# A change to a kernel

A Trainium2 kernel in raw Bass. Each change is traced through the code before it is run; then its result is given, and at the end why.

## The inputs

The reference program's inputs, by name, type and shape:

~~~text
x: float32 [4, 512, 512]
itok_BxS_13_99985: int32 [4, 512]
ctx_2048: float32 [4, 512, 512]
g_xattn: float32 [1]
g_ffn: float32 [1]
L0_ffn_input_ids: int32 [4, 256]
L0_ffn_gate_w: float32 [16, 512]
L0_ffn_gate_b: float32 [16]
L0_ffn_W1: float32 [16, 352, 512]
L0_ffn_W3: float32 [16, 352, 512]
L0_ffn_W2: float32 [16, 512, 352]
L0_ffn_Ws1: float32 [352, 512]
L0_ffn_Ws3: float32 [352, 512]
L0_ffn_Ws2: float32 [512, 352]
~~~

## The kernel

This version passes the check below. Parts that the changes do not touch are left out, as marked.

~~~python
import numpy as np
import concourse.bass as bass
from concourse import mybir
from contextlib import ExitStack
F32 = mybir.dt.float32
F32R = mybir.dt.float32r
BF16 = mybir.dt.bfloat16
I32 = mybir.dt.int32
ALU = mybir.AluOpType
ACT = mybir.ActivationFunctionType
AX = mybir.AxisListType
P = 128
TOK, D = 2048, 512
KD = D // P
NJ = TOK // P
E1, VOCAB1 = 4, 25000
NT = NJ + E1 - 1
E2, CAP = 16, 256
I_MLP = 352
NI = 3
IP = NI * P
LOG0 = I_MLP - 2 * P
TB = 4
NB = NJ // TB
BT = TB * P
NA = CAP // P
# ... lines 27 to 35 stand in the diff
def constants():
# ... lines 37 to 42 stand in the diff
    c[:, C_TOKJ:C_TOKJ + NJ] = np.arange(NJ)[None, :]
    c[:, C_KEEP:C_KEEP + E2 * NJ] = (np.arange(E2 * NJ) % NJ != 0)[None, :]
    c[:, C_EM:C_EM + E2] = np.arange(E2) - E2
    c[:, C_SPARE:C_SPARE + NQ] = np.arange(P)[:, None] + P * (np.arange(NQ) % NA)[None, :]
    return c
def gated_layer(nc, x, ids, ctx_t, gates, w13, w2, gate_b, const, out):
    stack = ExitStack()
    with stack:
        def sb(name, shape, dt=F32):
            return stack.enter_context(nc.sbuf_tensor(name, shape, dt))
        def sem(name):
            return stack.enter_context(nc.semaphore(name))
        xh = nc.dram_tensor("xh", (TOK, 2 * D), F32).ap()
        xh_rows = xh.rearrange("t (h d) -> (t h) d", h=2)
        xh_tiles = xh.rearrange("(p j) d -> j p d", j=NJ)
        out_tiles = out[0:TOK, :].rearrange("(p j) d -> j p d", j=NJ)
        PC = KD * IP
        assert PC == NI * D
        SW = 3 * PC
        CX = E1 * KD * D
# ... lines 63 to 66 left out
        ctx_hi, ctx_lo = arena[:, 0:CX], arena[:, CX:2 * CX]
        hT = [arena[:, 2 * CX + n * KD * P:2 * CX + (n + 1) * KD * P] for n in range(2)]
        gT = [arena[:, 2 * CX + (2 + n) * KD * P:2 * CX + (3 + n) * KD * P] for n in range(2)]
        bl0 = sb("bl0", [P, 2 * KD * BT], F32R)
        BLK = 2 * KD * BT
# ... lines 72 to 74 left out
        def halves(ap, n):
            v = ap.rearrange("p (h k n) -> p h k n", h=2, k=KD)
# ... lines 77 to 80 left out
                 for ap in (arena[:, A_H01:A_H01 + 4 * BT], bl0[:, BLK // 2:BLK])]
        def hidden_of(b, c, m):
            return hid2[:, b, m, :] if c == 2 else hid01[b % 2][:, m, c * BT:(c + 1) * BT]
        gl = halves(bl0[:, 0:BLK // 2], CAP)
        hid = arena[:, A_H2:A_H2 + 4 * NI * CAP].rearrange("p (r m n) -> p r m n", r=2, m=2)
        raw = sb("raw", [P, 3, PC])
# ... lines 87 to 92 stand in the diff
        tg = sb("tg", [P, 2])
# ... lines 94 to 103 stand in the diff
        w_slot = sb("w_slot", [P, NQ])
        cur = sb("cur", [P, 8], I32)
        front = sb("front", [P, 4, D])
        xa, h = front[:, 0:2, :], front[:, 2:4, :]
        xb = sb("xb", [P, 2, D])
        s_sb = sb("s_sb", [P, NI * CAP])
        gu = sb("gu", [P, NI * CAP])
        xh_sb = sb("xh_sb", [P, 2, 2 * D])
        stats = sb("stats", [P, 2, 6])
        mv = sb("mv", [P, 2, 2])
        nwt = sb("nwt", [P, 5, 2])
        ht = sb("ht", [P, 4, D])
        ys = sb("ys", [P, 2, D])
# ... lines 117 to 122 stand in the diff
                 log_sb[:, :].bitcast(BF16).rearrange("p (b n) -> p b n", b=NJ)]
        q_w = [qhot[:, (2 + 3 * k) * NJ * NQ:(5 + 3 * k) * NJ * NQ].rearrange("p (b n) -> p b n", b=NJ) for k in range(2)]
        def bank(name):
            return stack.enter_context(nc.psum_tensor(name, [P, 512], F32))
# ... lines 127 to 133 stand in the diff
        ctx_here = [sem(f"ctx_here{n}") for n in range(E1)]
        ctx_hi_done, ctx_lo_done = sem("ctx_hi_done"), sem("ctx_lo_done")
        tg_ready = sem("tg_ready")
        zeroed = sem("zeroed")
        spare_sent = sem("spare_sent")
        chain = sem("chain")
        r1_tot, r1_pre, r1_hot, r1_src, r1_idx = (sem(f"r1_{n}") for n in ("tot", "pre", "hot", "src", "idx"))
# ... lines 141 to 147 stand in the diff
        h_ready, hT_ps, hT_hi, hT_lo = (sem(n) for n in ("h_ready", "hT_ps", "hT_hi", "hT_lo"))
        p_ps, s_ready, gu_ready = (sem(n) for n in ("p_ps", "s_ready", "gu_ready"))
        gT_ps, gT_hi, gT_lo = (sem(n) for n in ("gT_ps", "gT_hi", "gT_lo"))
        y_ps, x1_ready, xh_ready = sem("y_ps"), sem("x1_ready"), sem("xh_ready")
        ht_here = [sem(f"ht_here{n}") for n in range(4)]
        x1_here = [sem(f"x1_here{n}") for n in range(2)]
        bT_ps, bT_hi, bT_lo = sem("bT_ps"), sem("bT_hi"), sem("bT_lo")
        gate_ps, up_ps, silu_ready, hid_ready, hid_hi, hid_lo = (
            sem(n) for n in ("gate_ps", "up_ps", "silu_ready", "hid_ready", "hid_hi", "hid_lo"))
        log_copied, log_ps, log_ready = sem("log_copied"), sem("log_ps"), sem("log_ready")
        y2_ps, y2_copied, o_ready = sem("y2_ps"), sem("y2_copied"), sem("o_ready")
        out_sent = [sem(f"out_sent{n}") for n in range(2)]
        soft_in, soft = sem("soft_in"), sem("soft")
        g_idx, add_idx = sem("g_idx"), sem("add_idx")
        g_here = [sem(f"g_here{n}") for n in range(4)]
        g_ps, g_hi, g_lo = sem("g_ps"), sem("g_hi"), sem("g_lo")
        up3_ps, silu3, hid3, hid3_hi, hid3_lo = (sem(n) for n in ("up3_ps", "silu3", "hid3", "hid3_hi", "hid3_lo"))
        y3_ps, y3_ready = sem("y3_ps"), sem("y3_ready")
        added = [sem(f"added{n}") for n in range(2)]
        EARLY = 2 * TB
        block = stack.enter_context(nc.Block())
        def as_f32(ap):
            return ap.bitcast(F32)
        def landed(q, par):
            return 8 * q + 8 * (2 - par)
# ... lines 173 to 178 stand in the diff
            with eng.Fori(0, (LOOP1 - LOOP0) // 2) as i:
                step(eng.snap(i * 2 + LOOP0), LOOP0 % 2, None)
                step(eng.snap(i * 2 + (LOOP0 + 1)), (LOOP0 + 1) % 2, None)
            for t in range(LOOP1, LAST):
                step(t, t % 2, t)
        def have(known, k):
            return known is None or 0 <= known + k < NT
        def had(known, k):
            return known is None or (known > FIRST and 0 <= known - 1 + k < NT)
        def stage3(eng, step):
            for e in range(3):
                step(e, e % 2, e)
            with eng.Fori(0, E2 // 2 - 3) as i:
                step(eng.snap(i * 2 + 3), 1, None)
                step(eng.snap(i * 2 + 4), 0, None)
            for e in range(E2 - 3, E2):
                step(e, e % 2, e)
        def ctx_raw(e):
            if e < 2:
                return raw_flat[:, e * KD * D:(e + 1) * KD * D]
            return (ht if e == 2 else xh_sb)[:, :, :].rearrange("p a d -> p (a d)")
        def piece(ap, c):
            return ap[:, c * PC:(c + 1) * PC]
        @block.sync
        def _(sp):
            def load(s, c, known=True):
                if not (known and isinstance(s, int) and s == 0):
# ... lines 206 to 217 stand in the diff
            sp.wait_ge(ctx_lo_done, E1)
            for c in range(3):
                load(0, c)
            for n in range(2):
                last = NT - 1 - (NT - 1 - n) % 2
                sp.wait_ge(xh_sent[n], landed(last, n))
            def load_ht(j):
                if j >= 4:
                    sp.wait_ge(bT_ps, j - 3)
                sp.dma_start(ht[:, j % 4, :], xh_tiles[j, :, D:2 * D]).then_inc(ht_here[j % 4], 16)
# ... lines 228 to 233 left out
            def store(j):
                sp.wait_ge(o_ready, j + 1)
                sp.dma_start(out_tiles[j, :, :], xh_sb[:, j % 2, 0:D]).then_inc(out_sent[j % 2], 16)
            for j in range(NJ):
                if j >= 2:
                    sp.wait_ge(o_ready, j - 1)
                sp.dma_start(xb[:, j % 2, :], xh_tiles[j, :, 0:D]).then_inc(x1_here[j % 2], 16)
# ... lines 241 to 247 left out
            with sp.Fori(2, E2 - 1) as s:
                load(sp.snap(s + 1), 1)
                load(s, 2)
                load(sp.snap(s + 2), 0)
            load(E2, 1)
            load(E2 - 1, 2)
            load(E2, 2)
            for a in range(NA):
                sp.wait_ge(added[a], 16 * E2)
        @block.gpsimd
        def _(pool):
            pool.memset(zeros[:, :], 0.0).then_inc(zeroed, 1)
            def index(n, table, q, col, done, count):
                pool.tensor_copy(cur[:, n:n + 1], table[:, bass.ds(q, 1), col]).then_inc(done, 1)
# ... lines 262 to 304 stand in the diff
                pool.wait_ge(y2_copied, j + 1)
                if j >= 2:
                    pool.wait_ge(out_sent[r], landed(j - 2, r))
                pool.tensor_tensor(xh_sb[:, r, 0:D], ys[:, r, :], xb[:, r, :], ALU.add).then_inc(o_ready, 1)
            for j in range(EARLY):
                base(j)
            def gather(e, r, free):
                for a in range(NA):
# ... lines 313 to 315 left out
                    i = index(n, idx2, e * NA + a, 0, g_idx, e * NA + a + 1)
                    pool.indirect_dma_start(ht[:, n, :], None, xh_rows, i).then_inc(g_here[n], 16)
# ... lines 318 to 332 left out
            for r in range(2):
                pool.wait_ge(out_sent[r], landed(NJ - 2 + r, r))
# ... lines 335 to 338 left out
            with pool.Fori(0, E2 // 2 - 3) as i:
                gather(pool.snap(i * 2 + 5), 1, True)
                add(pool.snap(i * 2 + 1), False)
                gather(pool.snap(i * 2 + 6), 0, True)
                add(pool.snap(i * 2 + 2), False)
            gather(E2 - 1, 1, True)
            for e in range(E2 - 5, E2):
# ... lines 346 to 353 stand in the diff
                act.activation(ctx_hi[:, e * KD * D:(e + 1) * KD * D], ctx_raw(e), ACT.Copy).then_inc(ctx_hi_done, 1)
            def norm(dst, src, col, done):
                act.activation(dst, src, ACT.Identity, scale=nwt[:, 3, col:col + 1],
                               bias=nwt[:, 4, col:col + 1]).then_inc(done, 1)
            def step(t, par, known):
                if have(known, -1):
                    act.wait_ge(gT_ps, t)
                    act.activation(gT[0], psT[1][:, :], ACT.Copy).then_inc(gT_hi, 1)
                if have(known, 0):
                    act.wait_ge(p_ps, t + 1)
                    if had(known, 0):
                        act.wait_ge(gu_ready, t)
                    act.activation(s_sb[:, 0:D], psG[0][:, :], ACT.Silu).then_inc(s_ready, 1)
                if have(known, 1):
                    act.wait_ge(hT_ps, t + 2)
                    act.activation(hT[0], psT[0][:, :], ACT.Copy).then_inc(hT_hi, 1)
                act.wait_ge(norm_ready, t + 3)
# ... lines 371 to 377 stand in the diff
            def split(s, c, r):
                act.wait_ge(raw_here[c], 16 * s + 16)
                act.activation(piece(SLOT[r][0], c), raw[:, c, :], ACT.Copy).then_inc(w_hi[c], 1)
            for c in range(3):
                split(0, c, 0)
            def transposed(j):
                act.wait_ge(bT_ps, j + 1)
                act.activation(bl[j // TB][0][:, :, (j % TB) * P:(j % TB + 1) * P], chunks(psT[j % 2][:, :]),
                               ACT.Copy).then_inc(bT_hi, 1)
            def silu(n):
# ... lines 388 to 392 left out
                if c == 2:
# ... lines 394 to 397 left out
                    act.activation(log_sb[:, :], psG[2 * (n % 2)][:, :], ACT.Copy).then_inc(log_copied, 1)
            def high(n):
# ... lines 400 to 405 left out
                act.activation(hidden_of(b, c, 0), gu[:, 0:BT], ACT.Copy).then_inc(hid_hi, 1)
# ... lines 407 to 409 left out
            def rows(j):
# ... lines 411 to 413 left out
                act.activation(ys[:, j % 2, :], psY[j % 2][:, :], ACT.Copy, scale=tg[:, 1:2]).then_inc(y2_copied, 1)
# ... lines 415 to 437 left out
            def gathered(e):
                for a in range(NA):
                    act.wait_ge(g_ps, e * NA + a + 1)
                    act.activation(gl[0][:, :, a * P:(a + 1) * P], chunks(psT[a][:, :]), ACT.Copy).then_inc(g_hi, 1)
            def rows3(e, first):
                if first:
                    act.wait_ge(r2_w, 1)
                for a in range(NA):
# ... lines 446 to 448 left out
                    act.activation(ys[:, a, :], psY[a][:, :], ACT.Copy,
                                   scale=w_slot[:, bass.ds(e * NA + a, 1)]).then_inc(y3_ready, 1)
            def step(e, r, known):
                more = known is None or known + 1 < E2
                def silu(c):
                    act.wait_ge(up3_ps, e * NI + c + 1)
                    if known != 0 and c == 0:
                        act.wait_ge(hid3, e * NI)
                    act.activation(s_sb[:, c * CAP:(c + 1) * CAP], psG[c][:, 0:CAP], ACT.Silu).then_inc(silu3, 1)
                def high(c):
                    act.wait_ge(hid3, e * NI + c + 1)
                    if known != 0 and c == 0:
                        act.wait_ge(y3_ps, e * NA - NA)
                    act.activation(hid[:, r, 0, c * CAP:(c + 1) * CAP], gu[:, c * CAP:(c + 1) * CAP],
                                   ACT.Copy).then_inc(hid3_hi, 1)
                if more:
                    split(e + 2, 1, r)
                silu(0)
                if known != 0:
                    act.wait_ge(y3_ps, e * NA - NA)
                split(e + 1, 2, 1 - r)
                high(0)
                silu(1)
                high(1)
                silu(2)
                if more:
                    gathered(e + 1)
                high(2)
                if known is None or known + 3 <= E2:
                    split(e + 3, 0, 1 - r)
                if known is None or known > 0:
                    rows3(e - 1, known == 1)
# ... lines 481 to 484 left out
            stage3(act, step)
            rows3(E2 - 1, False)
        @block.vector
        def _(dve):
            links = [0]
            def link(ins):
                links[0] += 1
                ins.then_inc(chain, 1)
                dve.wait_ge(chain, links[0])
            def S(n, w=1):
                return small[:, n * NJ:(n + w) * NJ]
            def SI(n, w=1):
                return small_i[:, n * NJ:(n + w) * NJ]
            def over(ap, n):
                return ap.unsqueeze(2).to_broadcast([P, ap.shape[1], n])
            def along(ap, n):
                return ap.unsqueeze(1).to_broadcast([P, n, ap.shape[1]])
            def low_ctx(e):
# ... lines 503 to 508 stand in the diff
                link(dve.tensor_scalar(S(e), S(0), float(VOCAB1 // E1 * e), None, ALU.is_ge))
# ... lines 510 to 560 stand in the diff
                                             ALU.mult, ALU.add).then_inc(x1_ready, 1)
                def low_h():
                    dve.wait_ge(hT_hi, t + 2)
                    dve.tensor_tensor(hT[1], psT[0][:, :], as_f32(hT[0]), ALU.subtract).then_inc(hT_lo, 1)
                def gate():
                    dve.wait_ge(s_ready, t + 1)
# ... lines 567 to 574 stand in the diff
                def low_g():
# ... lines 576 to 593 stand in the diff
                    dve.wait_ge(stats_done, NORMS(k, known))
# ... lines 595 to 601 stand in the diff
                    base = (NORMS(k, known) - 1) * NEWTON
                    n = [0]
                    def nw(ins):
                        n[0] += 1
                        ins.then_inc(newton, 1)
                        dve.wait_ge(newton, base + n[0])
                    V, Y, T, R, B = (nwt[:, m, cs] for m in range(5))
                    nw(dve.tensor_scalar(V, mv[:, cs, 1], EPS, 0.5, ALU.add, ALU.mult))
                    nw(dve.tensor_scalar(Y.bitcast(I32), V.bitcast(I32), -0.5, float(0x5f3759df - (1 << 22) - (1 << 31)),
                                         ALU.mult, ALU.add))
                    for m in range(3):
                        nw(dve.tensor_tensor(T, V, Y, ALU.mult))
                        nw(dve.tensor_tensor(T, T, Y, ALU.mult))
                        if m == 2:
                            if had(known, 2):
                                dve.wait_ge(h_ready, t + 2)
# ... lines 618 to 631 stand in the diff
                dve.tensor_tensor(piece(SLOT[r][1], c), raw[:, c, :], as_f32(piece(SLOT[r][0], c)),
                                  ALU.subtract).then_inc(w_lo[c], 1)
            for c in range(3):
                split(0, c, 0)
            def transposed(j):
                dve.wait_ge(bT_hi, j + 1)
                hi, lo = bl[j // TB]
                s = slice((j % TB) * P, (j % TB + 1) * P)
                dve.tensor_tensor(lo[:, :, s], chunks(psT[j % 2][:, :]), as_f32(hi[:, :, s]),
                                  ALU.subtract).then_inc(bT_lo, 1)
            def gate(n):
# ... lines 643 to 647 left out
                dve.tensor_tensor(gu[:, 0:BT], s_sb[:, 0:BT], psG[2 * (n % 2) + 1][:, :], ALU.mult).then_inc(hid_ready, 1)
            def low(n):
                b, c = SEQ[n]
                dve.wait_ge(hid_hi, n + 1)
                dve.tensor_tensor(hidden_of(b, c, 1), gu[:, 0:BT], as_f32(hidden_of(b, c, 0)),
                                  ALU.subtract).then_inc(hid_lo, 1)
# ... lines 654 to 669 left out
            B = [x_[:, :, :] for x_ in big]
            L = logits[:, :, :]
            dve.wait_ge(log_ready, NB)
            dve.scalar_tensor_tensor(B[0], L, -1.0, L, ALU.mult, ALU.max).then_inc(soft_in, 1)
            dve.wait_ge(soft, 1)
            dve.tensor_scalar(B[2], B[1], 1.0, None, ALU.add).then_inc(soft_in, 1)
# ... lines 676 to 684 left out
            dve.tensor_tensor(B[3], B[6], B[4], ALU.add).then_inc(soft_in, 1)
            dve.wait_ge(soft, 3)
            hidden(N_OF[0, 0])
            dve.wait_ge(in_bias, 16)
# ... lines 689 to 738 left out
            dve.scalar_tensor_tensor(idx2[:, :, 1], U[3], float(PAD), U[2], ALU.add, ALU.add).then_inc(r2_idx, 1)
# ... lines 740 to 763 left out
            def gathered(e):
                for a in range(NA):
                    dve.wait_ge(g_hi, e * NA + a + 1)
                    s = slice(a * P, (a + 1) * P)
                    dve.tensor_tensor(gl[1][:, :, s], chunks(psT[a][:, :]), as_f32(gl[0][:, :, s]),
                                      ALU.subtract).then_inc(g_lo, 1)
            def step(e, r, known):
                more = known is None or known + 1 < E2
                def gate(c):
                    s = slice(c * CAP, (c + 1) * CAP)
                    dve.wait_ge(silu3, e * NI + c + 1)
                    if known != 0 and c == 0:
                        dve.wait_ge(hid3_lo, e * NI)
                    dve.tensor_tensor(gu[:, s], s_sb[:, s], psG[c][:, CAP:2 * CAP], ALU.mult).then_inc(hid3, 1)
                def low(c):
                    s = slice(c * CAP, (c + 1) * CAP)
                    dve.wait_ge(hid3_hi, e * NI + c + 1)
                    dve.tensor_tensor(hid[:, r, 1, s], gu[:, s], as_f32(hid[:, r, 0, s]), ALU.subtract).then_inc(hid3_lo, 1)
                if more:
                    split(e + 2, 1, r)
                gate(0)
                split(e + 1, 2, 1 - r)
                low(0)
                gate(1)
                low(1)
                gate(2)
                if more:
                    gathered(e + 1)
                low(2)
                if known is None or known + 3 <= E2:
                    split(e + 3, 0, 1 - r)
                if known == 0:
                    dve.wait_ge(r2_wsrc, 1)
                    link(dve.tensor_copy(U[0], psG[3][:, 0:NQ]))
                    link(dve.tensor_tensor(U[1], psG[3][:, NQ:2 * NQ], U[0], ALU.add))
                    dve.tensor_tensor(w_slot[:, :], psG[3][:, 2 * NQ:3 * NQ], U[1], ALU.add).then_inc(r2_w, 1)
# ... lines 800 to 805 left out
            stage3(dve, step)
        @block.tensor
        def _(pe):
            def product(ps, left, right, n, total):
                for m, (a, b) in enumerate(((0, 0), (0, 1), (1, 0))):
                    ins = pe.matmul(ps, left[a], right[b], start=n == 0 and m == 0, stop=n == total - 1 and m == 2)
                return ins
            def transpose4(ps, src):
                for k in range(KD):
                    ins = pe.transpose(ps[:, k * P:(k + 1) * P], src[:, k * P:(k + 1) * P], ident)
# ... lines 816 to 828 stand in the diff
            def ctx(w, k):
                return [c[:, bass.ds(w * (KD * D) + k * D, D)] for c in (ctx_hi, ctx_lo)]
            def step(t, par, known):
                if have(known, 0):
                    w = weights(t)
                    pe.wait_ge(ctx_lo_done, pe.snap(w + 1))
                if have(known, -1):
                    pe.wait_ge(gu_ready, t)
                    transpose4(psT[1], gu[:, 0:D]).then_inc(gT_ps, 1)
                if have(known, 0):
                    pe.wait_ge(hT_lo, t + 1)
                    for k in range(KD):
                        s = slice(k * P, (k + 1) * P)
                        ins = product(psG[0][:, :], [hT[0][:, s], hT[1][:, s]], ctx(w, k), k, KD)
                    ins.then_inc(p_ps, 1)
                if have(known, 1):
                    pe.wait_ge(h_ready, t + 2)
                    transpose4(psT[0], h[:, (par + 1) % 2, :]).then_inc(hT_ps, 1)
                if have(known, -1):
                    v = weights(t - 1)
                    pe.wait_ge(gT_lo, t)
                    if have(known, -2):
                        pe.wait_ge(x1_ready, t - 1)
                    for k in range(KD):
                        s = slice(k * P, (k + 1) * P)
                        ins = product(psY[0][:, :], [gT[0][:, s], gT[1][:, s]], ctx(v, k), k, KD)
                    ins.then_inc(y_ps, 1)
            stage1(pe, step)
            def transposed(j):
# ... lines 858 to 860 left out
                else:
                    pe.wait_ge(gT_lo, NT)
                transpose4(psT[j % 2], ht[:, j % 4, :]).then_inc(bT_ps, 1)
            def up(n, between):
# ... lines 865 to 870 left out
                for m in range(2):
                    pe.wait_ge(w_lo[m], 1)
                    for k in range(KD):
                        o = k * IP + c * P
                        left = [piece(s, m)[:, o:o + P] for s in SLOT[0]]
                        ins = product(psG[2 * (n % 2) + m][:, :], left, [part[:, k, :] for part in bl[b]], k, KD)
                    ins.then_inc((gate_ps, up_ps)[m], 1)
# ... lines 878 to 888 left out
            def down(j):
# ... lines 890 to 897 left out
                for c in range(NI):
# ... lines 899 to 901 left out
                    ins = product(psY[j % 2][:, :], left, right, c, NI)
                ins.then_inc(y2_ps, 1)
            def to_slots(k, ps, q, ready, n):
                pe.wait_ge(ready, k + 1)
                for j in range(NJ):
                    ins = pe.matmul(ps[:, 0:n], onehot[k][:, j, :], q[k][:, j, :],
# ... lines 908 to 918 left out
            for b in range(NB):
# ... lines 920 to 922 left out
                if b:
                    down(TB * (b - 1))
                    down(TB * (b - 1) + 1)
                    if b == 1:
                        pe.wait_ge(r2_tot, 1)
                        pe.matmul(psT[0][:, 0:E2], tri, small[:, 4 * NJ:5 * NJ], start=True, stop=True).then_inc(r2_pre, 1)
                    if b == 2:
                        to_slots(1, psT[1], q_tok, r2_hot, 2 * NQ).then_inc(r2_src, 1)
# ... lines 931 to 933 left out
            def gathered(e, r, first):
                for a in range(NA):
                    n = 2 * r + a
                    pe.wait_ge(g_here[n], landed(e, r))
# ... lines 938 to 940 left out
            def down3(e, r, first):
                pe.wait_ge(hid3_lo, (e + 1) * NI)
                pe.wait_ge(w_lo[2], e + 2)
                for a in range(NA):
                    if not first:
                        pe.wait_ge(y3_ready, (e - 1) * NA + a + 1)
                    for c in range(NI):
# ... lines 948 to 950 left out
                        ins = product(psY[a][:, :], left, right, c, NI)
                    ins.then_inc(y3_ps, 1)
            def step(e, r, known):
                pe.wait_ge(g_lo, (e + 1) * NA)
                for m in range(2):
                    pe.wait_ge(w_lo[m], e + 2)
                for c in range(NI):
                    if known != 0:
                        pe.wait_ge(hid3, (e - 1) * NI + c + 1)
                    for m in range(2):
                        for k in range(KD):
                            o = k * IP + c * P
                            left = [piece(s, m)[:, o:o + P] for s in SLOT[1 - r]]
                            ins = product(psG[c][:, m * CAP:(m + 1) * CAP], left,
                                          [part[:, k, :] for part in gl], k, KD)
                    ins.then_inc(up3_ps, 1)
                if known is None or known + 1 < E2:
                    gathered(e + 1, 1 - r, False)
                if known == 0:
                    to_slots(0, psG[3], q_w, r2_whot, 3 * NQ)
                    to_slots(1, psG[3], q_w, r2_whot, 3 * NQ).then_inc(r2_wsrc, 1)
                if known is None or known > 0:
                    down3(e - 1, r, known == 1)
# ... lines 974 to 980 left out
def S12(small):
    return small[:, 12 * NJ:13 * NJ]
# ... lines 983 to 1016 left out
~~~

## The check

Each version is built for the chip and then run in the instruction-level simulator with its race detector on. The run must end, and the outputs must be finite and agree with the reference within bounds. A version can fail by a data race, a semaphore race, a deadlock, NaN or inf, wrong values, a read of memory that it has not written, or a refusal by the build. The simulator fills memory that was never written with NaN and refuses most reads of bytes that still belong to an earlier tile.

## Change 1, to the kernel above

~~~diff
--- before.py
+++ after.py
@@ -27,9 +27,10 @@
 NQ = E2 * NA
 EPS = 1e-5
 PAD = TOK
-C_ID, C_TRI, C_ONE, C_IOTA = 0, P, 2 * P, 3 * P
+C_TRI, C_LOW, C_ONE, C_IOTA = 0, P, 2 * P, 3 * P
 C_TOKP, C_TOKJ = 4 * P, 4 * P + NJ
-C_KEEP = C_TOKJ + NJ
+C_ID = C_TOKJ + NJ
+C_KEEP = C_ID + P
 C_EM = C_KEEP + E2 * NJ
 C_SPARE = C_EM + E2
 C_END = C_SPARE + NQ
@@ -37,6 +38,7 @@
     c = np.zeros((P, C_END), np.float32)
     c[:, C_ID:C_ID + P] = np.eye(P)
     c[:, C_TRI:C_TRI + P] = np.triu(np.ones((P, P)), 1)
+    c[:, C_LOW:C_LOW + P] = np.tril(np.ones((P, P)), -1)
     c[:, C_ONE:C_ONE + P] = 1.0
     c[:, C_IOTA:C_IOTA + P] = np.arange(P)[None, :]
     c[:, C_TOKP:C_TOKP + NJ] = NJ * np.arange(P)[:, None] - PAD
@@ -87,6 +89,7 @@
         raw_flat = raw[:, :, :].rearrange("p a b -> p (a b)")
         cst = sb("cst", [P, C_END])
         ident, tri, ones = cst[:, C_ID:C_ID + P], cst[:, C_TRI:C_TRI + P], cst[:, C_ONE:C_ONE + P]
+        low_tri = cst[:, C_LOW:C_LOW + P]
         iota = cst[:, C_IOTA:C_IOTA + P]
         tok_part = [cst[:, c:c + NJ] for c in (C_TOKP, C_TOKJ)]
         gate_in = sb("gate_in", [P, 2])
@@ -94,10 +97,12 @@
         tok_i = sb("tok_i", [P, NJ], I32)
         bias_b = sb("bias_b", [P, E2])
         small = sb("small", [P, 32 * NJ])
-        big = [sb(f"big{n}", [P, NJ, E2]) for n in range(7)]
+        big_all = sb("big", [P, 7 * NJ * E2])
+        big = [big_all[:, n * NJ * E2:(n + 1) * NJ * E2].rearrange("p (j e) -> p j e", j=NJ) for n in range(7)]
         qhot = sb("qhot", [P, 2 * NJ * 4 * NQ], BF16)
         small_i = sb("small_i", [P, 6 * NJ], I32)
-        cnt_i = sb("cnt_i", [P, 2, E1], I32)
+        digits = sb("digits", [P, P], BF16)
+        lo_digit = sb("lo_digit", [P, NJ], BF16)
         idx1 = sb("idx1", [P, NT, 2], I32)
         tile_e = sb("tile_e", [P, NT], I32)
         idx2 = sb("idx2", [P, NQ, 2], I32)
@@ -117,6 +122,7 @@
         log_sb = sb("log_sb", [P, BT])
         logits = sb("logits", [P, NJ, E2])
         zeros = log_sb
+        onehot1 = big_all[:, 0:NJ * P // 2].bitcast(BF16).rearrange("p (b n) -> p b n", n=P)
         onehot = [front[:, 2 * k:2 * k + 2, :].rearrange("p a d -> p (a d)").bitcast(BF16)
                   .rearrange("p (b n) -> p b n", n=P) for k in range(2)]
         q_tok = [qhot[:, 0:NJ * 2 * NQ].rearrange("p (b n) -> p b n", b=NJ),
@@ -127,7 +133,9 @@
         psT = [bank(f"psT{n}") for n in range(2)]
         psG = [bank(f"psG{n}") for n in range(4)]
         psY = [bank(f"psY{n}") for n in range(2)]
-        in_const, in_ids, in_gates, in_bias = (sem(n) for n in ("in_const", "in_ids", "in_gates", "in_bias"))
+        in_const, in_rest, in_ids, in_gates, in_bias = (
+            sem(n) for n in ("in_const", "in_rest", "in_ids", "in_gates", "in_bias"))
+        digits_ready, tile_ready = sem("digits_ready"), sem("tile_ready")
         raw_here = [sem(f"raw_here{c}") for c in range(3)]
         w_hi = [sem(f"w_hi{c}") for c in range(3)]
         w_lo = [sem(f"w_lo{c}") for c in range(3)]
@@ -141,7 +149,7 @@
         r2_tot, r2_pre, r2_hot, r2_src, r2_idx = (sem(f"r2_{n}") for n in ("tot", "pre", "hot", "src", "idx"))
         r2_whot, r2_wsrc, r2_w = (sem(f"r2_{n}") for n in ("whot", "wsrc", "w"))
         xa_idx, xb_idx, xh_idx = sem("xa_idx"), sem("xb_idx"), sem("xh_idx")
-        xa_here = [sem(f"xa_here{n}") for n in range(2)]
+        xa_here = [sem(f"xa_here{n}") for n in range(4)]
         xb_here = [sem(f"xb_here{n}") for n in range(2)]
         xh_sent = [sem(f"xh_sent{n}") for n in range(2)]
         stats_done, mv_done, newton, norm_ready = (sem(n) for n in ("stats_done", "mv_done", "newton", "norm_ready"))
@@ -173,6 +181,13 @@
         def chunks(ap):
             return ap.rearrange("p (k t) -> p k t", k=KD)
         FIRST, LOOP0, LOOP1, LAST = -2, 5, 17, NT + 2
+        def xa_of(t, par, known):
+            return ys[:, par, :] if known in (0, 1) else xa[:, par, :]
+        def xa_landed(eng, t, par, known):
+            if known is not None and known < 2:
+                eng.wait_ge(xa_here[known + 2], 16)
+            else:
+                eng.wait_ge(xa_here[par], landed(t, par))
         def stage1(eng, step):
             for t in range(FIRST, LOOP0):
                 step(t, t % 2, t)
@@ -206,12 +221,11 @@
                     sp.wait_ge(w_lo[c], s)
                 src = (w13[bass.ds(s, 1), :, c, :] if c < 2 else w2[bass.ds(s, 1), :, :])
                 sp.dma_start(raw[:, c, :], src.rearrange("a p n -> (a p) n")).then_inc(raw_here[c], 16)
-            sp.dma_start(tok_i[:, :], ids).then_inc(in_ids, 16)
-            sp.dma_start(cst[:, :], const).then_inc(in_const, 16)
-            sp.dma_start(gate_in[:, :], gates).then_inc(in_gates, 16)
-            sp.dma_start(bias_b[:, :], gate_b).then_inc(in_bias, 16)
+            sp.dma_start(cst[:, 0:C_ID], const[:, 0:C_ID]).then_inc(in_const, 16)
+            sp.dma_start(cst[:, C_ID:C_END], const[:, C_ID:C_END]).then_inc(in_rest, 16)
             for e in range(E1):
                 sp.dma_start(ctx_raw(e), ctx_t[e, :, :]).then_inc(ctx_here[e], 16)
+            sp.dma_start(bias_b[:, :], gate_b).then_inc(in_bias, 16)
             sp.wait_ge(zeroed, 1)
             for a in range(NA):
                 sp.dma_start(out[TOK + a * P:TOK + (a + 1) * P, :], zeros[:, :]).then_inc(spare_sent, 16)
@@ -262,43 +276,36 @@
                 pool.wait_ge(done, count)
                 pool.nop(nofuse=True)
                 return bass.IndirectOffsetOnAxis(ap=cur[:, n:n + 1], axis=0)
+            def rows_of(t, col):
+                return bass.IndirectOffsetOnAxis(ap=idx1[:, t, col:col + 1], axis=0)
+            def gather_xa(t):
+                if 4 <= t < 6:
+                    pool.wait_ge(h_ready, t - 3)
+                elif t >= 6:
+                    pool.wait_ge(h_ready, t - 1)
+                buf = ys[:, t % 2, :] if t in (2, 3) else xa[:, t % 2, :]
+                pool.indirect_dma_start(buf, None, x, rows_of(t, 0)).then_inc(xa_here[t if t < 4 else t % 2], 16)
+            def gather_xb(t):
+                if t >= 2:
+                    pool.wait_ge(x1_ready, t - 1)
+                pool.indirect_dma_start(xb[:, t % 2, :], None, x, rows_of(t, 0)).then_inc(xb_here[t % 2], 16)
+            def scatter(t):
+                pool.wait_ge(xh_ready, t + 1)
+                pool.indirect_dma_start(xh, rows_of(t, 1), xh_sb[:, t % 2, :], None,
+                                        bounds_check=TOK - 1, oob_is_err=False).then_inc(xh_sent[t % 2], 16)
             pool.wait_ge(r1_idx, 1)
-            for q in range(2):
-                pool.indirect_dma_start(xa[:, q, :], None, x, index(q, idx1, q, 0, xa_idx, q + 1)).then_inc(xa_here[q], 16)
-            def low_ctx(e, part=0, parts=1):
-                pool.wait_ge(ctx_hi_done, e + 1)
-                pool.wait_ge(ctx_lo_done, e)
-                n = KD * D // parts
-                here = slice(part * n, (part + 1) * n)
-                c = slice(e * KD * D + part * n, e * KD * D + (part + 1) * n)
-                i = pool.tensor_tensor(ctx_lo[:, c], ctx_raw(e)[:, here], as_f32(ctx_hi[:, c]), ALU.subtract)
-                if part == parts - 1:
-                    i.then_inc(ctx_lo_done, 1)
-            low_ctx(E1 - 2)
-            def step(t, par, known):
-                if have(known, 0):
-                    if had(known, -1):
-                        pool.wait_ge(x1_ready, t - 1)
-                    i = index(2 + par, idx1, t, 0, xb_idx, t + 1)
-                    pool.indirect_dma_start(xb[:, par, :], None, x, i).then_inc(xb_here[par], 16)
-                if have(known, 4):
-                    pool.wait_ge(h_ready, t + 3)
-                    i = index(par, idx1, t + 4, 0, xa_idx, t + 5)
-                    pool.indirect_dma_start(xa[:, par, :], None, x, i).then_inc(xa_here[par], 16)
-                if have(known, -2):
-                    pool.wait_ge(xh_ready, t - 1)
-                    i = index(4 + par, idx1, t - 2, 1, xh_idx, t - 1)
-                    pool.indirect_dma_start(xh, i, xh_sb[:, par, :], None,
-                                            bounds_check=TOK - 1, oob_is_err=False).then_inc(xh_sent[par], 16)
-            for t in range(FIRST, LOOP0):
-                step(t, t % 2, t)
-                if t in (FIRST, FIRST + 1):
-                    low_ctx(E1 - 1, t - FIRST, 2)
-            with pool.Fori(0, (LOOP1 - LOOP0) // 2 - 1) as i:
-                step(pool.snap(i * 2 + LOOP0), LOOP0 % 2, None)
-                step(pool.snap(i * 2 + (LOOP0 + 1)), (LOOP0 + 1) % 2, None)
-            for t in range(LOOP1 - 2, LAST):
-                step(t, t % 2, t)
+            for t in range(4):
+                gather_xa(t)
+            gather_xb(0)
+            gather_xb(1)
+            gather_xa(4)
+            gather_xa(5)
+            for t in range(2, LAST):
+                if t < NT:
+                    gather_xb(t)
+                if t + 4 < NT:
+                    gather_xa(t + 4)
+                scatter(t - 2)
             def base(j):
                 r = j % 2
                 pool.wait_ge(x1_here[r], landed(j, r))
@@ -346,8 +353,12 @@
                 add(e, False)
         @block.scalar
         def _(act):
+            act.dma_start(tok_i[:, :], ids).then_inc(in_ids, 16)
+            act.dma_start(gate_in[:, :], gates).then_inc(in_gates, 16)
             act.wait_ge(in_gates, 16)
             act.activation(tg[:, :], gate_in[:, :], ACT.Tanh).then_inc(tg_ready, 1)
+            act.wait_ge(in_const, 16)
+            act.activation(digits[:, :], iota, ACT.Copy).then_inc(digits_ready, 1)
             act.activation(s_sb[:, D:D + 2], gate_in[:, :], ACT.Silu)
             for e in range(E1):
                 act.wait_ge(ctx_here[e], 16)
@@ -371,7 +382,7 @@
                 if have(known, 2):
                     if had(known, 1):
                         act.wait_ge(hT_ps, t + 1)
-                    norm(h[:, par, :], xa[:, par, :], 0, h_ready)
+                    norm(h[:, par, :], xa_of(t, par, known), 1 if known == 0 else 0, h_ready)
                 if have(known, -2):
                     norm(xh_sb[:, par, D:2 * D], xh_sb[:, par, 0:D], 1, xh_ready)
             stage1(act, step)
@@ -503,6 +514,7 @@
                 dve.wait_ge(ctx_hi_done, e + 1)
                 c = slice(e * KD * D, (e + 1) * KD * D)
                 dve.tensor_tensor(ctx_lo[:, c], ctx_raw(e), as_f32(ctx_hi[:, c]), ALU.subtract).then_inc(ctx_lo_done, 1)
+            dve.memset(S(12)[:, 0:1], 0.0)
             dve.wait_ge(in_ids, 16)
             link(dve.tensor_copy(S(0), tok_i[:, :]))
             for e in range(1, E1):
@@ -510,51 +522,52 @@
             link(dve.tensor_scalar(S(4), S(1), -1.0, 1.0, ALU.mult, ALU.add))
             link(dve.tensor_tensor(S(5, 2), S(1, 2), S(2, 2), ALU.subtract))
             link(dve.tensor_copy(S(7), S(3)))
+            link(dve.tensor_tensor(S(3), S(1), S(2), ALU.add))
+            link(dve.tensor_tensor(S(3), S(3), S(7), ALU.add))
             dve.wait_ge(in_const, 16)
-            link(dve.tensor_tensor_scan(S(8, E1), cst[:, C_KEEP:C_KEEP + E1 * NJ], S(4, E1), 0.0, ALU.mult, ALU.add))
-            run = S(8, E1).rearrange("p (e j) -> p e j", e=E1)
-            dve.tensor_copy(S(12)[:, 0:E1], run[:, :, NJ - 1]).then_inc(r1_tot, 1)
+            run = S(8, E1)
+            link(dve.tensor_tensor_scan(run, ones[:, 0:E1 * NJ], S(4, E1), 0.0, ALU.mult, ALU.add))
+            run = run.rearrange("p (e j) -> p e j", e=E1)
+            dve.tensor_copy(S(12)[:, 1:E1 + 1], run[:, :, NJ - 1]).then_inc(r1_tot, 1)
             dve.wait_ge(r1_pre, 1)
-            link(dve.tensor_scalar(cnt_i[:, 0, :], psY[0][:, E1:2 * E1], float(P - 1), None, ALU.add))
-            link(dve.tensor_scalar(cnt_i[:, 1, :], cnt_i[:, 0, :], -P, None, ALU.bitwise_and))
-            link(dve.tensor_copy(S(13)[:, 0:E1], cnt_i[:, 1, :]))
-            link(dve.tensor_tensor_scan(S(14)[:, 0:E1], ones[:, 0:E1], S(13)[:, 0:E1], 0.0, ALU.mult, ALU.add))
-            link(dve.tensor_tensor(S(15)[:, 0:E1], S(14)[:, 0:E1], S(13)[:, 0:E1], ALU.subtract))
-            link(dve.tensor_tensor(S(16)[:, 0:E1], S(15)[:, 0:E1], psY[0][:, 0:E1], ALU.add))
-            link(dve.tensor_tensor(S(17, E1).rearrange("p (e j) -> p e j", e=E1), run, over(S(16)[:, 0:E1], NJ), ALU.add))
+            link(dve.tensor_tensor(S(17, E1).rearrange("p (e j) -> p e j", e=E1), run, over(psY[0][:, 0:E1], NJ), ALU.add))
             link(dve.tensor_tensor(S(21, E1), S(17, E1), S(4, E1), ALU.mult))
             link(dve.tensor_reduce(S(25), S(21, E1).rearrange("p (e j) -> p j e", e=E1), AX.X, ALU.add))
             link(dve.tensor_scalar(SI(0), S(25), -1.0, None, ALU.add))
             link(dve.tensor_scalar(SI(1), SI(0), P - 1, None, ALU.bitwise_and))
+            link(dve.tensor_copy(lo_digit[:, :], SI(1)))
+            dve.wait_ge(digits_ready, 1)
+            dve.tensor_tensor(onehot1, along(digits[:, :], NJ), over(lo_digit[:, :], P), ALU.is_equal)
             link(dve.tensor_scalar(SI(2), SI(0), 7, None, ALU.arith_shift_right))
-            link(dve.tensor_copy(S(26, 2), SI(1, 2)))
-            dve.tensor_tensor(onehot[0], along(iota, NJ), over(S(26), P), ALU.is_equal)
+            link(dve.tensor_copy(S(26), SI(2)))
+            link(dve.tensor_tensor(S(27), S(26), S(3), ALU.add))
             q = q_tok[0]
             link(dve.tensor_tensor(q_w[0][:, :, 0:NT], along(iota[:, 0:NT], NJ), over(S(27), NT), ALU.is_equal))
             dve.tensor_tensor(q[:, :, 0:NT], q_w[0][:, :, 0:NT], over(tok_part[0], NT), ALU.mult)
             dve.tensor_tensor(q[:, :, NT:2 * NT], q_w[0][:, :, 0:NT], over(tok_part[1], NT), ALU.mult).then_inc(r1_hot, 1)
-            link(dve.tensor_scalar(S(28, 2)[:, 0:NT], iota[:, 0:NT], float(P), S(14)[:, 0:1], ALU.mult, ALU.is_ge))
-            for e in range(1, E1 - 1):
-                link(dve.tensor_scalar(S(30, 2)[:, 0:NT], iota[:, 0:NT], float(P), S(14)[:, e:e + 1], ALU.mult, ALU.is_ge))
-                link(dve.tensor_tensor(S(28, 2)[:, 0:NT], S(28, 2)[:, 0:NT], S(30, 2)[:, 0:NT], ALU.add))
-            link(dve.tensor_copy(tile_e[:, :], S(28, 2)[:, 0:NT]))
-            low_ctx(0)
+            link(dve.tensor_scalar(S(14)[:, 0:E1], psY[0][:, E1:2 * E1], 1.0 / P, -(P - 1.0) / P, ALU.mult, ALU.add))
+            link(dve.tensor_tensor(S(14)[:, 0:E1], S(14)[:, 0:E1], iota[:, 0:E1], ALU.add))
+            past = [S(n, 2)[:, 0:NT] for n in (8, 10)]
+            link(dve.tensor_scalar(past[0], iota[:, 0:NT], S(14)[:, 1:2], None, ALU.is_ge))
+            link(dve.scalar_tensor_tensor(past[1], iota[:, 0:NT], S(14)[:, 2:3], past[0], ALU.is_ge, ALU.add))
+            dve.scalar_tensor_tensor(tile_e[:, :], iota[:, 0:NT], S(14)[:, 3:4], past[1],
+                                     ALU.is_ge, ALU.add).then_inc(tile_ready, 1)
             dve.wait_ge(r1_src, 1)
             link(dve.tensor_copy(S(30, 2)[:, 0:NT], psY[1][:, 0:NT]))
             src = S(28, 2)[:, 0:NT]
             link(dve.scalar_tensor_tensor(src, psY[1][:, NT:2 * NT], float(PAD), S(30, 2)[:, 0:NT], ALU.add, ALU.add))
             dve.tensor_scalar(idx1[:, :, 0], src, float(TOK - 1), None, ALU.min)
             dve.tensor_copy(idx1[:, :, 1], src).then_inc(r1_idx, 1)
+            low_ctx(0)
             low_ctx(1)
+            low_ctx(2)
             dve.wait_ge(tg_ready, 1)
             NEWTON = 11
             def step(t, par, known):
-                one, two = have(known, 2), have(known, -2)
+                one, two = have(known, 2) and known != 0, have(known, -2)
                 if two:
                     dve.wait_ge(y_ps, t - 1)
                     dve.wait_ge(xb_here[par], landed(t - 2, par))
-                    if known == 2:
-                        dve.wait_ge(ctx_lo_done, E1)
                     if known is None or known >= 4:
                         dve.wait_ge(xh_sent[par], landed(t - 4, par))
                     dve.scalar_tensor_tensor(xh_sb[:, par, 0:D], psY[0][:, :], tg[:, 0:1], xb[:, par, :],
@@ -567,8 +580,6 @@
                     if had(known, 0):
                         dve.wait_ge(gT_ps, t)
                     dve.tensor_tensor(gu[:, 0:D], s_sb[:, 0:D], psG[0][:, :], ALU.mult).then_inc(gu_ready, 1)
-                if known == FIRST + 1:
-                    low_h()
                 if known == 0:
                     gate()
                     low_h()
@@ -576,18 +587,20 @@
                     if have(known, -1):
                         dve.wait_ge(gT_hi, t)
                         dve.tensor_tensor(gT[1], psT[1][:, :], as_f32(gT[0]), ALU.subtract).then_inc(gT_lo, 1)
-                cs = slice(0 if one else 1, 2 if two else 1)
+                pair = known == FIRST + 1
+                cs = slice(0 if one else 1, 2 if two or pair else 1)
                 i = None
                 if one:
-                    dve.wait_ge(xa_here[par], landed(t + 2, par))
-                    i = dve.bn_stats(stats[:, 0, :], xa[:, par, :])
+                    xa_landed(dve, t, par, known)
+                    i = dve.bn_stats(stats[:, 0, :], xa_of(t, par, known))
+                if pair:
+                    xa_landed(dve, 0, 0, 0)
+                    i = dve.bn_stats(stats[:, 1, :], xa_of(0, 0, 0))
                 if two:
                     dve.wait_ge(x1_ready, t - 1)
                     i = dve.bn_stats(stats[:, 1, :], xh_sb[:, par, 0:D])
                 k = t + 2
-                if not (one or two):
-                    dve.tensor_copy(stats[:, 0, 0:1], cst[:, 0:1]).then_inc(norm_ready, 1)
-                else:
+                if one or two:
                     i.then_inc(stats_done, 1)
                 low_g()
                 if one or two:
@@ -595,7 +608,7 @@
                     dve.nop(nofuse=True)
                     if one:
                         i = dve.bn_aggr(mv[:, 0, :], stats[:, 0, :])
-                    if two:
+                    if two or pair:
                         i = dve.bn_aggr(mv[:, 1, :], stats[:, 1, :])
                     i.then_inc(mv_done, 1)
                     dve.wait_ge(mv_done, NORMS(k, known))
@@ -618,14 +631,18 @@
                             if had(known, -2):
                                 dve.wait_ge(xh_ready, t - 2)
                         nw(dve.scalar_tensor_tensor(R if m == 2 else Y, T, -1.5, Y, ALU.add, ALU.mult))
+                        if pair and m == 0:
+                            low_h()
                     assert n[0] == NEWTON
-                    dve.scalar_tensor_tensor(B, mv[:, cs, 0], -1.0, R, ALU.mult, ALU.mult).then_inc(norm_ready, 1)
+                    dve.scalar_tensor_tensor(B, mv[:, cs, 0], -1.0, R, ALU.mult, ALU.mult).then_inc(norm_ready, 2 if pair else 1)
+                if pair:
+                    low_ctx(3)
                 if have(known, 0) and known != 0:
                     gate()
                 if have(known, 1) and known not in (FIRST + 1, 0):
                     low_h()
             def NORMS(k, known):
-                return k + 1
+                return (1, 2, None, 3)[k] if known is not None and known < 2 else k
             stage1(dve, step)
             def split(s, c, r):
                 dve.wait_ge(w_hi[c], s + 1)
@@ -816,13 +833,15 @@
                 return ins
             pe.wait_ge(in_const, 16)
             pe.wait_ge(r1_tot, 1)
-            pe.matmul(psY[0][:, 0:E1], tri, S12(small)[:, 0:E1], start=True, stop=True)
+            pe.matmul(psY[0][:, 0:E1], tri, S12(small)[:, 1:E1 + 1], start=True, stop=False)
+            pe.matmul(psY[0][:, 0:E1], low_tri, S12(small)[:, 0:E1], start=False, stop=True)
             pe.matmul(psY[0][:, E1:2 * E1], ones, S12(small)[:, 0:E1], start=True, stop=True).then_inc(r1_pre, 1)
             pe.wait_ge(r1_hot, 1)
             for j in range(NJ):
-                ins = pe.matmul(psY[1][:, 0:2 * NT], onehot[0][:, j, :], q_tok[0][:, j, 0:2 * NT], start=j == 0, stop=j == NJ - 1)
+                ins = pe.matmul(psY[1][:, 0:2 * NT], onehot1[:, j, :], q_tok[0][:, j, 0:2 * NT], start=j == 0, stop=j == NJ - 1)
             ins.then_inc(r1_src, 1)
-            pe.wait_ge(r1_idx, 1)
+            pe.wait_ge(in_rest, 16)
+            pe.wait_ge(tile_ready, 1)
             pe.nop(nofuse=True)
             def weights(t):
                 return pe.value_load(tile_e[0:1, bass.ds(t, 1)], min_val=0, max_val=E1 - 1)
~~~

### Trace

1. Diff hunks, in order.
 - Constants: `C_TRI, C_LOW, C_ONE, C_IOTA` at 0, 128, 256, 384; `C_ID` at 544, `C_KEEP` at 672; `constants()` fills C_LOW.
 - SBUF: `low_tri`; `big_all` holds the seven `big`; `digits`, `lo_digit` are new; `cnt_i` goes; `onehot1` overlays `big_all`.
 - Semaphores: `in_rest`, `digits_ready`, `tile_ready`; four `xa_here`.
 - Helpers `xa_of`, `xa_landed`, with `ys` used for tiles 2 and 3.
 - SP: `cst` in two loads; `bias_b` later; ids and gates move to ACT.
 - Pool: unrolled gathers and scatters index straight from `idx1`; `low_ctx` goes.
 - ACT: writes `digits`; norm of tile 2 uses column 1.
 - DVE: new sorting, `tile_e`, all `low_ctx`, the pair step, `NORMS`.
 - PE: one extra matmul, `onehot1`, new waits.

2. Constant split. The first load covers columns 0:544: tri, low, ones, iota, and both token tables (512:528, 528:544). DVE and ACT read only those after `in_const`. `ident` lies at 544:672; PE waits `in_rest` before any transpose. KEEP, EM and SPARE serve the second routing, whose lines are partly left out, but DVE reaches it only through many PE transposes issued after `in_rest`. Ordered through that chain.

3. Does the new sort give valid slots? The scan multiplies by `ones[:, 0:64]`, so it never resets at an expert: `run[e,j]` includes the partition's earlier experts. `S(12)[:,1:5]` is inclusive C_q[e]; column 0 is zero by memset, on the same in-order DVE queue as the copy that raises `r1_tot`. A matmul gives lhsT.T @ rhs: tri adds C_q[e] for q<p, and `low_tri` adds C_q[e-1] (columns 0:4) for q>p. With `run`, that is all tokens of earlier experts plus the rank within e: a dense position. Tile = (pos>>7) + expert, with `S(3)` = S1+S2+S7 formed after `S(5,2)` and `S(7)` used the old S3; each is linked. Along the sorted order the pair (block, expert) rises in steps, so block + expert never collides. Largest is 15+3=18 < NT=19.

4. Tile owner. Column 4+e of `psY[0]` is T_e, tokens before expert e. `S(14)` = (T_e-127)/128 + e, exact in binary. An integer t passes `is_ge` exactly when t >= floor(T_e/128)+e, the first tile of e. T_1=130 gives 3/128+1, so t=2 is the first, as is 130>>7 + 1 = 2. The three flags sum to 0..3. `past` overlays S(8..11), whose last reader, S(17), is linked. The int32 write carries `tile_ready`, and PE waits on it, with its nop, before `value_load`.

5. PSUM. The pair of matmuls into `psY[0][:,0:4]` is start then accumulate on the same columns; the next group's start clears bits but not data, as the Trainium skill states of the zero region, and the first group is finished. DVE reads `psY[0]` after `r1_pre`, while PE next writes `psY[1]`: another bank. PE returns to `psY[0]` only after stage work that DVE starts later. Each DVE instruction has one PSUM input.

6. `onehot1` and digits. 1024 floats of 1792 become 2048 bf16, viewed [128,16,128]. Values 0..127 are exact in bf16. ACT writes `digits` before `digits_ready`; `lo_digit` is linked. PE reads after `r1_hot`, from a later instruction of the same queue. DVE rewrites `big` long after `r1_src`. Token multiples of 16 up to 2048 are exact too. Nothing is left unwritten here.

7. Gather counts. Tiles 0,1 go to `xa` (semaphores 0,1), 2,3 to `ys` (2,3), 4 and 5 back to `xa` after `h_ready` 1 and 2. DVE at known=2 waits `landed(2,0)` = 16+16 = 32: tiles 0 and 4. At t=5: 40+8=48: tiles 1, 5, 7. Last, t=16 for tile 18: 128+16=144: tiles 0,4,6,...,18, nine of them. Tile t>=6 waits `h_ready` t-1, which covers tile t-2. `xb` waits `x1_ready` t-1, likewise. `ys` is next written by ACT long after it waits for `hT_ps` 4, from a PE transpose that waited for `h_ready` 4, which covers ACT's norms of both tiles, made after DVE's statistics.

8. Norm counts with step 0 skipped. Step -2: `stats_done` 1, `norm_ready` 1. Step -1 (pair): `stats_done` 2, Newton base 11, `norm_ready` +2 = 3. Step 0: neither `one` nor `two`; ACT's wait for 3 is met. Step 1: NORMS=3, ready 4. Step 2: NORMS=k=4, ready 5=t+3. ACT at step -1 waits for 2, met by the jump to 3 from one engine. The overview says compute semaphores go up by 1, yet all `norm_ready` increments come from DVE in order and `then_inc` takes a count; no printed line forbids 2.

9. Is column 1 overwritten early? Step 0's norm of tile 2 reads `nwt` rows 3 and 4, column 1. DVE writes column 1 again at step 2, after `h_ready` 4, which covers tile 2. Step 1 writes column 0 after `h_ready` 3. Safe.

10. Deadlock in the pair step? `low_h` at m=0 waits `hT_hi` 1, which needs PE's transpose of tile 0, which needs `h_ready` 1 from step -2. `low_ctx(3)` waits `ctx_hi_done` 4, done by ACT before stage 1. PE's step 0 waits at most `ctx_lo_done` 4, raised at DVE's step -1 with no need of PE step 0. The removed wait on `ctx_lo_done` before writing `xh_sb` is replaced by DVE's own order: it reads `xh_sb` for ctx 3 at step -1 and writes it at step 2.

11. Pool order. Before the loop: xa 0..3, xb 0,1, xa 4,5. At t=2: xb(2) waits `x1_ready` 1 (DVE step 2, tile 4 already gathered), xa(6) waits `h_ready` 5 (ACT step 2), scatter(0) waits `xh_ready` 1 (later in ACT step 2). DVE step 4 needs xa(6), xb(2) and scatter(0), all issued without it. The last trip, t=20, is scatter(18) alone. No cycle.

12. Is reading `idx1[:, t, col:col+1]` directly sound? It is a [128,1] column, written whole under `r1_idx`, which Pool waits on first. The old nop after a wait is gone, but it followed Pool's own copy, which no longer exists. The tile index is a Python integer, so no register is involved. SBUF growth is under 1 KiB.

13. The riskiest new access is DVE's and ACT's read of tile 2 in `ys` under a doubled `norm_ready`; `xa_here[2]` and the +2 close it. Remaining doubt: the increment of 2, the bare wait in front of an indirect DMA, and unseen lines. The forecast is a pass.

Verdict before the run: it passes the check (chance of passing: 82 in 100).

### Result

The version passed the check. It also gave the right result on a Trainium2 chip.

## Why change 1 passed

A near version failed with a data race:

~~~text
RaceCondition: Single-core race (core 0)
WRITE(small) without proper synchronization with prior op READ(small) which is DVE instruction #30, but this WRITE is only synchronized with DVE instructions through #29.
Prior Instruction I-1556 : DVE TensorScalarPtr wait:S[chain]>=24 out=[dt.int32@tile_e_set:[[19, 128], [1, 19]]] in=[dt.float32@cst_set+384:[[976, 128], [1, 19]], dt.float32@small_set+227:[[512, 128], [1, 1]], dt.float32@small_set+480:[[512, 128], [1, 19]]] op0=AluOpType.is_ge reverse0=False op1=AluOpType.add reverse1=False apply_transpose=False is_tensor_scalar_addr=False is_scalar_tensor_tensor=True is_tensor_tensor_scan=False negate_second_output=False  update:S[tile_ready]++1
[cut]
~~~

From that version to this one:

~~~diff
--- before.py
+++ after.py
@@ -548,5 +548,5 @@
             link(dve.tensor_scalar(S(14)[:, 0:E1], psY[0][:, E1:2 * E1], 1.0 / P, -(P - 1.0) / P, ALU.mult, ALU.add))
             link(dve.tensor_tensor(S(14)[:, 0:E1], S(14)[:, 0:E1], iota[:, 0:E1], ALU.add))
-            past = [S(n, 2)[:, 0:NT] for n in (28, 30)]
+            past = [S(n, 2)[:, 0:NT] for n in (8, 10)]
             link(dve.tensor_scalar(past[0], iota[:, 0:NT], S(14)[:, 1:2], None, ALU.is_ge))
             link(dve.scalar_tensor_tensor(past[1], iota[:, 0:NT], S(14)[:, 2:3], past[0], ALU.is_ge, ALU.add))
~~~

The place that could most easily have broken is the scratch behind `tile_e`. The instruction that writes `tile_e` reads `past[1]` and carries `.then_inc(tile_ready, 1)` instead of `link`, so DVE never waits for it on `chain`. The next DVE write is `link(dve.tensor_copy(S(30, 2)[:, 0:NT], psY[1][:, 0:NT]))`. The `r1_src` wait before it gives no order: PE raises `r1_src` after `r1_hot`, which DVE raised before the `tile_e` instruction.

The line that keeps this right is `for n in (8, 10)`. `past[1]` is then columns 160 to 178 of `small`, clear of S(30, 2), which starts at 480. The older contents of S(8) to S(11) are finished with: `S(17, E1)` is linked, and the copy into `S(12)` is covered through `r1_tot` and `r1_pre`.

With `(28, 30)` the scratch was S(30, 2) itself. The message names the reader: I-1556, writing `tile_e_set`, with an input at `small_set+480` (30 × 16), DVE instruction #30, while the later write is ordered only through #29. The writer is cut off; it is very likely that copy. The deciding rule comes from the message: DVE's own order alone does not order a DVE write after an earlier DVE read of the same bytes; a wait or an explicit drain covering that read does. No chip run of the near version is shown.

The trace in hindsight. The forecast was right, but no step tested the spot where the near version broke. Step 4 checked the earlier use of the scratch ("`past` overlays S(8..11), whose last reader, S(17), is linked") and did not ask what next overwrites `past[1]` while the unlinked `tile_e` instruction may still read it. Steps 7 to 9 recount correctly: 32, 48 and 144 for the gathers, `norm_ready` 3 after the pair. Step 10 gives a wrong reason for a true conclusion: by the rule in the message, "DVE's own order" alone does not cover the DVE read of `xh_sb` in `low_ctx(3)` before the DVE write at step 2. What covers it is that DVE, at its step 1, waits on `stats_done` and `newton`, which DVE instructions after that read raise. The result settles the open doubts of step 13: the +2 on `norm_ready` and the wait directly before an indirect DMA both passed, in the simulator and on the chip. Step 2 rested partly on left-out lines of the second routing.

To carry over. When a change replaces a linked DVE instruction by one that signals another semaphore, check the scratch it reads against the next DVE write of those columns, and whether any wait between them covers that read.
